# A change to a kernel

A Trainium2 kernel in raw Bass. Each change is traced through the code before it is run; then its result is given, and at the end why.

## The inputs

From the reference program:

~~~python
kernel_name = 'mk_vit_tower_d1_tok_img1024_r4_cdf952'
~~~

The reference program's inputs, by name, type and shape:

~~~text
x: float32 [16, 3, 256, 256]
L0_tok_scharr: float32 [2, 1, 3, 3]
L0_attn_W_dq: float32 [256, 64]
L0_attn_W_uq: float32 [64, 256]
L0_attn_W_dkv: float32 [256, 64]
L0_attn_W_uk: float32 [64, 256]
L0_attn_W_uv: float32 [64, 256]
L0_attn_W_o: float32 [256, 256]
L0_ffn_weight: float32 [256, 256]
~~~

## The kernel

This version passes the check below. Parts that the changes do not touch are left out, as marked.

~~~python
import concourse.bass as bass
from concourse import mybir
from contextlib import ExitStack
F32 = mybir.dt.float32
BF16 = mybir.dt.bfloat16
ALU = mybir.AluOpType
ACT = mybir.ActivationFunctionType
AX = mybir.AxisListType
P = 128
IMAGES = 16
CH = 3
S = 256
D = 256
T = S // P
DC = 64
H = 16
DK = D // H
GRAY = (0.2989, 0.587, 0.114)
EPS = 1e-5
TAPS = 3
FILTERS = 2
RB = 32
NB = S // RB
RI = RB + TAPS - 1
KC = TAPS * RI
FOOT = TAPS * RB
ROW_LOADS = TAPS + RI - RB
W2 = D + 2
PARTS = 3
SLOTS = 2 * PARTS
SLOTS_OF_PART = (slice(0, 5, 4), slice(1, 6, 4), slice(2, 4))
PRODUCTS = 6
FROM_Q = ((0, 0), (1, 0), (0, 2))
FROM_K = ((4, 1), (4, 1), (3, 1))
OPERAND_LOADS = len(FROM_Q) + len(FROM_K)
KQ = PRODUCTS * DK
BL = 32
STEPS = S // BL - 1
KB = KQ + STEPS
KM = KB + PARTS
G = 4
NG = H // G
HALF = H // T
VW = 32
NQ = S // VW
MASK = -3.0e38
SCALE = DK ** -0.5
FIRST = -4
LAST = IMAGES + 2
H_RING = 5
V_RING = 4
ST_RING = 3
ON_VECTOR = 2
def live(n):
    return 0 <= n < IMAGES
def upto(n):
    return min(max(n + 1, 0), IMAGES)
def head_of(g, i):
    return (g // 2) * HALF + g % 2 + 2 * i
def need(engine, semaphore, count):
    if count > 0:
        engine.wait_ge(semaphore, count)
def build(nc, x, scharr, w_dq, w_uq, w_dkv, w_uk, w_uv, w_o, w_ffn, out):
    gray_dram = nc.dram_tensor("gray_padded", [IMAGES, S + 2, W2], F32, kind="Internal").ap()
    parts_dram = nc.dram_tensor("qk_parts", [IMAGES, SLOTS, T, P, S], BF16, kind="Internal").ap()
    with ExitStack() as ctx:
        def sb(name, shape, dt=F32):
            return ctx.enter_context(nc.sbuf_tensor(name, shape, dt))
        def sem(name):
            return ctx.enter_context(nc.semaphore(name))
# ... lines 71 to 91 left out
        signs = sb("signs", [P, T, D])
# ... lines 93 to 130 left out
        bank = ctx.enter_context(nc.psum_tensor("bank", [P, 8, 512], F32))
# ... lines 132 to 145 left out
        ps_w = bank[:, 7, :].rearrange("p (c o) -> p c o", c=T)
# ... lines 147 to 154 left out
        out_in = sem("out_in")
# ... lines 156 to 163 left out
        signed = sem("signed")
        turned = sem("turned")
# ... lines 166 to 171 left out
        parts_out = [sem(f"parts_out{i}") for i in range(2)]
        third_out = [sem(f"third_out{i}") for i in range(2)]
# ... lines 174 to 180 left out
        abs_done = sem("abs_done")
# ... lines 182 to 190 left out
        xt_copied = sem("xt_copied")
        c_done = sem("c_done")
        c_copied = sem("c_copied")
        qk_done = sem("qk_done")
        v_done = sem("v_done")
        v_copied = sem("v_copied")
        part0_done = sem("part0_done")
        rest_done = sem("rest_done")
# ... lines 199 to 202 left out
        max_hi_done = sem("max_hi_done")
# ... lines 204 to 208 left out
        k1_done = sem("k1_done")
# ... lines 210 to 212 left out
        o_turned = sem("o_turned")
# ... lines 214 to 217 left out
        y_done = sem("y_done")
# ... lines 219 to 226 left out
        yt_copied = sem("yt_copied")
        ffn_done = sem("ffn_done")
        z_done = sem("z_done")
        block = ctx.enter_context(nc.Block())
        @block.sync
        def _(sp):
            def load_x(n):
                need(sp, gray_done, upto(n - 2))
                sp.dma_start(x_sb[:, n % 2, :, :, :],
                             x[n:n + 1].rearrange("a c (t p) w -> p (a c) t w", p=P)
                             ).then_inc(x_in[n % 2], 16)
# ... lines 238 to 258 left out
            def store_slots(n, slots, done):
                sp.dma_start(parts_dram[n:n + 1, slots].rearrange("a c t p s -> p (a c t) s"),
                             parts[:, n % 2, slots, :, :].rearrange("p c t s -> p (c t) s")).then_inc(done, 16)
            def store_parts(n):
                sp.wait_ge(part1_done, n + 1)
                for slots in (slice(0, 2), slice(4, 6)):
                    store_slots(n, slots, parts_out[n % 2])
            def store_third(n):
                sp.wait_ge(part2_done, n + 1)
                store_slots(n, SLOTS_OF_PART[2], third_out[n % 2])
            def load_operands(n, groups):
                slot = T * P * S
                for hf in range(T):
                    for j in groups:
                        for st, (first, stride) in ((q_st, FROM_Q[j]), (k_st, FROM_K[j])):
                            sp.dma_start(st[j * 2 * DK:(j + 1) * 2 * DK, n % ST_RING, hf, :, :],
                                         bass.AP(parts_dram.tensor, (n * SLOTS + first) * slot + hf * P * S,
                                                 [[HALF * S, DK], [stride * slot, 2], [1, HALF * S]])
                                         ).then_inc(st_in[n % ST_RING], 16)
            def load_early(n):
                sp.wait_ge(parts_out[n % 2], 2 * 16 * (n // 2 + 1))
                need(sp, k1_done, NG * (n - ST_RING + 1))
                load_operands(n, (0, 1))
            def load_late(n):
                sp.wait_ge(third_out[n % 2], 16 * (n // 2 + 1))
                load_operands(n, (2,))
            def store_z(n):
                need(sp, z_done, n + 1)
                sp.dma_start(out[n:n + 1].rearrange("a (t p) d -> p (a t) d", p=P),
                             z[:, n % 2, :, :]).then_inc(z_out[n % 2], 16)
            def load_taps():
                sp.dma_start(taps_row[:, :, :, :].rearrange("p f y x -> p (f y x)"),
# ... lines 291 to 297 left out
            def load_projections():
                sp.dma_start(w_c[:, :, 0:DC], w_dq.rearrange("(t p) c -> p t c", p=P)).then_inc(weights_in, 16)
                sp.dma_start(w_c[:, :, DC:2 * DC], w_dkv.rearrange("(t p) c -> p t c", p=P)
                             ).then_inc(weights_in, 16)
                sp.dma_start(raw_qk[0:DC, :], w_uq).then_inc(up_in, 16)
                sp.dma_start(raw_qk[DC:2 * DC, :], w_uk).then_inc(up_in, 16)
                sp.dma_start(w_v[DC:2 * DC, :], w_uv).then_inc(weights_in, 16)
            def load_outputs():
                sp.dma_start(raw_w[:, :, :], w_ffn.rearrange("(t p) i -> p t i", p=P)).then_inc(ffn_in, 16)
                sp.dma_start(w_out[:, :, :], w_o.rearrange("(t p) n -> p t n", p=P)).then_inc(out_in, 16)
            load_x(0)
            load_taps()
# ... lines 310 to 314 left out
            sp.dma_start(q_st[KQ:KB, :, :, :, :].rearrange("p n t h s -> p (n t h) s"),
                         steps_q[:, :].unsqueeze(1).to_broadcast([STEPS, ST_RING * H, S])).then_inc(steps_in, 16)
            sp.dma_start(k_st[KQ:KM, :, :, :, :].rearrange("p n t h s -> p (n t h) s"),
                         steps_k[:, :].unsqueeze(1).to_broadcast([STEPS + PARTS, ST_RING * H, S])
                         ).then_inc(steps_in, 16)
            for i in range(FIRST, LAST + 1):
                if live(i + 1):
                    store_parts(i + 1)
                    load_early(i + 1)
                    store_third(i + 1)
                    load_late(i + 1)
                if live(i - 3):
                    store_z(i - 3)
                if live(i + 5) and i > FIRST:
                    load_x(i + 5)
                if live(i + 4):
                    store_gray(i + 4)
                    load_rows(i + 4)
                if i == -4:
                    load_projections()
                if i == -3:
                    load_outputs()
            for s in range(2):
                sp.wait_ge(z_out[s], 16 * IMAGES // 2)
        @block.gpsimd
        def _(pool):
            def draw_diagonals():
                for dx in range(TAPS):
                    if dx:
# ... lines 344 to 377 left out
            def sum_edges(n):
                pool.wait_ge(abs_done, T * (n + 1))
                need(pool, y_done, upto(n - H_RING))
                need(pool, xn_done, T * upto(n - H_RING))
                pool.tensor_tensor(h_ring[:, n % H_RING, :, :], edge[:, :, 0, :], edge[:, :, 1, :],
                                   ALU.add).then_inc(h_done, 1)
            def scale_x(n):
                pool.wait_ge(mv_done, T * (n + 1))
                need(pool, xn_done, T * n)
                pool.tensor_scalar(var[:, :], mv[:, :, 1], EPS, None, ALU.add).then_inc(var_done, 1)
                pool.tensor_scalar(less[:, :], mv[:, :, 0], -1.0, None, ALU.mult).then_inc(less_done, 1)
                pool.wait_ge(var_done, n + 1)
                pool.tensor_tensor(rstd[:, :], var[:, :], power[:, :], ALU.pow).then_inc(rstd_done, 1)
                pool.wait_ge(rstd_done, n + 1)
                pool.wait_ge(less_done, n + 1)
                pool.tensor_tensor(shift[:, :], less[:, :], rstd[:, :], ALU.mult).then_inc(shift_done, 1)
            def scale_y(n):
                pool.wait_ge(mv2_done, T * (n + 1))
                need(pool, yn_done, T * n)
                pool.tensor_scalar(var2[:, :], mv2[:, :, 1], EPS, None, ALU.add).then_inc(var2_done, 1)
                pool.tensor_scalar(less2[:, :], mv2[:, :, 0], -1.0, None, ALU.mult).then_inc(less2_done, 1)
                pool.wait_ge(var2_done, n + 1)
                pool.tensor_tensor(rstd2[:, :], var2[:, :], power[:, :], ALU.pow).then_inc(rstd2_done, 1)
                pool.wait_ge(rstd2_done, n + 1)
                pool.wait_ge(less2_done, n + 1)
                pool.tensor_tensor(shift2[:, :], less2[:, :], rstd2[:, :], ALU.mult).then_inc(shift2_done, 1)
            def third_part(n):
                pool.wait_ge(part1_done, n + 1)
                pool.tensor_tensor(parts[:, n % 2, SLOTS_OF_PART[2], :, :], rest[:, :, :, :],
                                   parts[:, n % 2, SLOTS_OF_PART[1], :, :],
                                   ALU.subtract).then_inc(part2_done, 1)
# ... lines 409 to 423 left out
            def normalize(n, c):
                k = T * n + c + 1
                pool.wait_ge(recip_done, k)
                need(pool, at_done, k - T)
                pool.tensor_tensor(attn[:, c, :, :, :].rearrange("p q x d -> p x q d"), u[:, c, :, :, 0:DK],
                                   recip[:, c, :, :].unsqueeze(3).to_broadcast([P, 2, NQ, DK]),
                                   ALU.mult).then_inc(attn_done, 1)
# ... lines 431 to 445 left out
            pool.memset(v_ring[:, :, :, :, DK:VW], 1.0).then_inc(ones_set, 1)
            pool.wait_ge(drawn, 2 * TAPS + 4)
            pool.wait_ge(ones_set, 1)
            for i in range(FIRST, LAST + 1):
                if live(i - 1):
                    cut_max(i - 1, 1)
                if live(i + 2):
                    sum_edges(i + 2)
                    scale_x(i + 2)
                if live(i - 2):
                    normalize(i - 2, 1)
                if live(i + 1) and i + 1 >= ON_VECTOR:
                    third_part(i + 1)
                if live(i):
                    cut_max(i, 0)
                if live(i - 1):
                    normalize(i - 1, 0)
                if live(i - 2):
                    scale_y(i - 2)
        @block.scalar
        def _(act):
            def first_gray(n):
                act.wait_ge(x_in[n % 2], 16 * (n // 2 + 1))
                need(act, gray_out[n % 2], 16 * (n // 2))
                nc.scalar.activation(gray[:, n % 2, :, 1:D + 1], x_sb[:, n % 2, 0, :, :],
                                     ACT.Copy, scale=GRAY[0]).then_inc(red_done, 1)
            def both_edges(n):
                need(act, h_done, n)
                for t in range(T):
                    act.wait_ge(filters_done, T * n + t + 1)
                    nc.scalar.activation(edge[:, t, :, :], ps_edge[:, t, :, :], ACT.Abs).then_inc(abs_done, 1)
            def normalize_x(n):
                act.wait_ge(shift_done, n + 1)
                need(act, xt_done, n)
                for t in range(T):
                    nc.scalar.activation(xn[:, t, :], h_ring[:, n % H_RING, t, :], ACT.Identity,
                                         bias=shift[:, t:t + 1], scale=rstd[:, t:t + 1]).then_inc(xn_done, 1)
            def copy_xt(n):
                act.wait_ge(xt_done, n + 1)
                need(act, c_done, n)
                nc.scalar.copy(xn_t[:, :, :], ps_xt).then_inc(xt_copied, 1)
            def copy_c(n):
                act.wait_ge(c_done, n + 1)
                need(act, v_done, n)
                nc.scalar.copy(c_t[:, :], ps_c).then_inc(c_copied, 1)
            def first_part(n):
                need(act, parts_out[n % 2], 2 * 16 * (n // 2))
                need(act, third_out[n % 2], 16 * (n // 2))
                act.wait_ge(qk_done, n + 1)
                for i in (1, 0):
                    nc.scalar.copy(parts[:, n % 2, 4 * i, :, :], ps_qk[i]).then_inc(part0_done, 1)
            def second_part(n):
                act.wait_ge(rest_done, 2 * (n + 1))
                nc.scalar.copy(parts[:, n % 2, SLOTS_OF_PART[1], :, :], rest[:, :, :, :]).then_inc(part1_done, 1)
            def copy_v(n):
                act.wait_ge(v_done, n + 1)
                act.wait_ge(ones_set, 1)
                need(act, o_done, NG * upto(n - V_RING))
                nc.scalar.copy(v_ring[:, n % V_RING, :, :, 0:DK],
                               ps_v.rearrange("p t (h d) -> p t h d", d=DK)).then_inc(v_copied, 1)
            def copy_max_rows(n, hf):
                act.wait_ge(mt_done, 2 * n + hf + 1)
                need(act, row_in[0], 16 * (n + hf))
                need(act, row_in[1], 16 * n)
                nc.scalar.copy(top_rows[:, :], ps_mt[0:PARTS * HALF, 0:S]).then_inc(mt_copied, 1)
                act.wait_ge(mt_copied, 2 * n + hf + 1)
                act.dma_start(q_st[KB:KM, n % ST_RING, hf, :, :], top_rows[:, :]).then_inc(row_in[hf], 16)
            def exp_first(n, g):
                at = NG * n + g
                act.wait_ge(k0_done, at + 1)
                need(act, o_done, at - NG + 1)
                nc.scalar.activation(probs[:, g, :, 0:S].rearrange("p h (b s) -> p b h s", b=T), ps_k0, ACT.Exp, scale=SCALE).then_inc(exp0_done, 1)
            def exp_second(n, g):
                at = NG * n + g
                act.wait_ge(k1_done, at + 1)
                nc.scalar.activation(probs[:, g, :, S:S + P], ps_k1, ACT.Exp, scale=SCALE).then_inc(exp1_done, 1)
            def normalize_y(n):
                act.wait_ge(shift2_done, n + 1)
                need(act, yt_done, n)
                for t in range(T):
                    nc.scalar.activation(yn[:, t, :], y[:, n % 2, t, :], ACT.Identity,
                                         bias=shift2[:, t:t + 1], scale=rstd2[:, t:t + 1]).then_inc(yn_done, 1)
            def copy_yt(n):
                act.wait_ge(yt_done, n + 1)
                need(act, ffn_done, n)
                nc.scalar.copy(yn_t[:, :, :], ps_yt).then_inc(yt_copied, 1)
            act.wait_ge(warmed, 1)
            nc.scalar.activation(first[:, :], first[:, :], ACT.Copy)
            act.wait_ge(bordered, 1)
            for i in range(FIRST, LAST + 1):
                if live(i - 1):
                    exp_first(i - 1, 0)
                    exp_second(i - 1, 0)
                if live(i + 1):
                    second_part(i + 1)
                    copy_v(i + 1)
                if live(i - 1):
                    copy_max_rows(i - 1, 1)
                if live(i - 3):
                    copy_yt(i - 3)
                if live(i + 2):
                    normalize_x(i + 2)
                if live(i - 1):
                    exp_first(i - 1, 1)
                    exp_second(i - 1, 1)
                if live(i + 4):
                    first_gray(i + 4)
                if live(i + 2):
                    copy_xt(i + 2)
                if live(i - 1):
                    exp_first(i - 1, 2)
                    exp_second(i - 1, 2)
                if live(i):
                    copy_max_rows(i, 0)
                if live(i + 2):
                    copy_c(i + 2)
                if live(i - 1):
                    exp_first(i - 1, 3)
                    exp_second(i - 1, 3)
                if live(i + 2) and i < 0:
                    first_part(i + 2)
                if live(i + 3):
                    both_edges(i + 3)
                if live(i + 2) and i >= 0:
                    first_part(i + 2)
                if live(i - 2):
                    normalize_y(i - 2)
        @block.vector
        def _(dve):
            def make_band():
                dve.wait_ge(taps_in, (1 + RI - RB) * 16)
                for dx in range(TAPS):
                    shift_rows = slice(dx * RB, (dx + 1) * RB)
# ... lines 579 to 595 left out
            def make_up():
                dve.wait_ge(up_in, 2 * 16)
                nc.vector.tensor_copy(w_qk[:, :, :, :],
                                      raw_qk[:, :].rearrange("p (t h d) -> p t d h", t=T, d=DK)
                                      ).then_inc(up_ready, 1)
            def make_signs():
                dve.wait_ge(ffn_in, 16)
                nc.vector.tensor_scalar(above[:, :, :], raw_w[:, :, :], 0.0, None, ALU.is_gt).then_inc(compared, 1)
                dve.wait_ge(compared, 1)
                nc.vector.scalar_tensor_tensor(signs[:, :, :], raw_w[:, :, :], 0.0, above[:, :, :],
                                               ALU.is_lt, ALU.subtract).then_inc(signed, 1)
            def copy_signs():
                dve.wait_ge(turned, 1)
                nc.vector.tensor_scalar(w_sign[:, :, :], ps_w, -1.0, None, ALU.mult).then_inc(sign_ready, 1)
            def rest_of_gray(n):
                g = gray[:, n % 2, :, 1:D + 1]
                dve.wait_ge(red_done, n + 1)
                nc.vector.scalar_tensor_tensor(g, x_sb[:, n % 2, 1, :, :], GRAY[1], g,
                                               ALU.mult, ALU.add).then_inc(green_done, 1)
                dve.wait_ge(green_done, n + 1)
                nc.vector.scalar_tensor_tensor(g, x_sb[:, n % 2, 2, :, :], GRAY[2], g,
                                               ALU.mult, ALU.add).then_inc(gray_done, 1)
            def measure_h(n):
                dve.wait_ge(h_done, n + 1)
                for t in range(T):
                    nc.vector.bn_stats(stats[:, t, :], h_ring[:, n % H_RING, t, :]).then_inc(stats_done, 1)
                need(dve, shift_done, n)
                for t in range(T):
                    dve.wait_ge(stats_done, T * n + t + 1)
                    nc.vector.bn_aggr(mv[:, t, :], stats[:, t, :]).then_inc(mv_done, 1)
            def rest_of_parts(n):
                need(dve, part2_done, n)
                for k, i in enumerate((1, 0)):
                    dve.wait_ge(part0_done, 2 * n + k + 1)
                    nc.vector.tensor_tensor(rest[:, i, :, :], ps_qk[i], parts[:, n % 2, 4 * i, :, :],
                                            ALU.subtract).then_inc(rest_done, 1)
            def third_part(n):
                dve.wait_ge(part1_done, n + 1)
                nc.vector.tensor_tensor(parts[:, n % 2, SLOTS_OF_PART[2], :, :], rest[:, :, :, :],
                                        parts[:, n % 2, SLOTS_OF_PART[1], :, :],
                                        ALU.subtract).then_inc(part2_done, 1)
            def max_hi(n, g):
                if g % 2 == 0:
                    need(dve, cut[1], 2 * n - 1 + g // 2)
                dve.wait_ge(hi_done, NG * n + g + 1)
                nc.vector.tensor_reduce(top[:, 1, g // 2, :, g % 2], ps_hi.rearrange("p b h s -> p h b s"), AX.XY, ALU.max,
                                        negate=True).then_inc(max_hi_done, 1)
            def max_lo(n, g):
                dve.wait_ge(lo_done, NG * n + g + 1)
                nc.vector.tensor_reduce(top[:, 0, g // 2, :, g % 2], ps_lo, AX.X, ALU.max,
                                        negate=True).then_inc(max_lo_done, 1)
            def turn_values(n, g):
                c, x = g // 2, g % 2
                dve.wait_ge(o_done, NG * n + g + 1)
                need(dve, attn_done, T * (n - 1) + c + 1)
                nc.vector.transpose(u[:, c, x, :, :].rearrange("p q d -> p (q d)"), ps_o).then_inc(o_turned, 1)
            def invert(n, c):
                dve.wait_ge(o_turned, NG * n + 2 * c + 2)
                nc.vector.reciprocal(recip[:, c, :, :], u[:, c, :, :, DK]).then_inc(recip_done, 1)
            def turn_attn(n, c):
                dve.wait_ge(attn_done, T * n + c + 1)
                need(dve, proj_done, n - 1)
                nc.vector.transpose(a_t[:, n % 2, c, :],
                                    attn[:, c, :, :, :].rearrange("p q x d -> p (q x d)")).then_inc(at_done, 1)
            def add_y(n):
                dve.wait_ge(proj_done, n + 1)
                need(dve, yn_done, T * (n - 1))
                nc.vector.tensor_tensor(y[:, n % 2, :, :], ps_y, h_ring[:, n % H_RING, :, :],
                                        ALU.add).then_inc(y_done, 1)
                dve.wait_ge(y_done, n + 1)
                for t in range(T):
                    nc.vector.bn_stats(stats2[:, t, :], y[:, n % 2, t, :]).then_inc(stats2_done, 1)
                need(dve, shift2_done, n)
                for t in range(T):
                    dve.wait_ge(stats2_done, T * n + t + 1)
                    nc.vector.bn_aggr(mv2[:, t, :], stats2[:, t, :]).then_inc(mv2_done, 1)
            def add_z(n):
                dve.wait_ge(ffn_done, n + 1)
                need(dve, z_out[n % 2], 16 * (n // 2))
                nc.vector.tensor_tensor(z[:, n % 2, :, :], ps_z, y[:, n % 2, :, :], ALU.add).then_inc(z_done, 1)
            nc.vector.memset(first[:, :], 0.0).then_inc(warmed, 1)
            for i in range(FIRST, LAST + 1):
                if live(i + 1):
                    rest_of_parts(i + 1)
                    if i + 1 < ON_VECTOR:
                        third_part(i + 1)
                if live(i + 2) and i < 2:
                    measure_h(i + 2)
                if live(i):
                    max_hi(i, 0)
                if live(i - 2):
                    turn_values(i - 2, 3)
                    invert(i - 2, 1)
                if live(i + 2) and i >= 2:
                    measure_h(i + 2)
                if live(i):
                    max_lo(i, 0)
                if i == -2:
                    make_up()
                if i == -1:
                    make_signs()
                if live(i):
                    max_hi(i, 1)
                if live(i - 1):
                    turn_values(i - 1, 0)
                if live(i):
                    max_lo(i, 1)
                if live(i - 2):
                    turn_attn(i - 2, 1)
                if i == 0:
                    copy_signs()
                if live(i + 4):
                    rest_of_gray(i + 4)
                if i == -4:
                    make_band()
                if live(i - 3):
                    add_z(i - 3)
                if live(i):
                    max_hi(i, 2)
                if live(i - 1):
                    turn_values(i - 1, 1)
                    invert(i - 1, 0)
                if live(i):
                    max_lo(i, 2)
                if live(i - 2):
                    add_y(i - 2)
                if live(i):
                    max_hi(i, 3)
                if live(i - 1):
                    turn_values(i - 1, 2)
                    turn_attn(i - 1, 0)
                if live(i):
                    max_lo(i, 3)
        @block.tensor
        def _(pe):
            two = G // 2
            def turn(dst, src, done):
                for c in range(T):
                    for t in range(T):
                        last = nc.tensor.transpose(dst[:, c, t * P:(t + 1) * P],
                                                   src[:, t, c * P:(c + 1) * P], ident[:, :])
                last.then_inc(done, 1)
            def product(dst, src_t, w, done):
                for t in range(T):
                    for c in range(T):
                        last = nc.tensor.matmul(dst[:, t, :], src_t[:, c, t * P:(t + 1) * P], w[:, c, :],
                                                start=(c == 0), stop=(c == T - 1))
                last.then_inc(done, 1)
            def filters(n):
                pe.wait_ge(rows_in[n % 2], ROW_LOADS * 16 * (n // 2 + 1))
                need(pe, max_hi_done, NG * upto(n - 3))
                need(pe, abs_done, T * n)
                for t in range(T):
                    for f in range(FILTERS):
                        for b in range(P // RB):
                            last = nc.tensor.matmul(ps_edge[b * RB:(b + 1) * RB, t, f, :], band[0:KC, f, :],
                                                    rows[0:KC, n % 2, t * (P // RB) + b, :],
                                                    start=True, stop=True)
                    last.then_inc(filters_done, 1)
            def turn_x(n):
                pe.wait_ge(xn_done, T * (n + 1))
                need(pe, o_turned, NG * upto(n - 4) + (1 if live(n - 3) else 0))
                need(pe, rest_done, 2 * n)
                turn(ps_xt, xn, xt_done)
            def compress(n):
                pe.wait_ge(xt_copied, n + 1)
                need(pe, o_turned, NG * upto(n - 4) + (2 if live(n - 3) else 0))
                for c in range(T):
                    last = nc.tensor.matmul(ps_c, w_c[:, c, :], xn_t[:, c, :], start=(c == 0), stop=(c == T - 1))
                last.then_inc(c_done, 1)
            def expand_qk(n):
                pe.wait_ge(c_copied, n + 1)
                need(pe, o_turned, NG * upto(n - 4) + (3 if live(n - 3) else 0))
                need(pe, v_copied, upto(n - 1))
                need(pe, y_done, upto(n - 4))
                for t in range(T):
                    for i, low in ((0, 0), (1, DC)):
                        last = nc.tensor.matmul(ps_qk[i][:, t, :],
                                                w_qk[low:low + DC, t, :, :].rearrange("p d h -> p (d h)"),
                                                c_t[low:low + DC, :], start=True, stop=True)
                last.then_inc(qk_done, 1)
            def expand_v(n):
                pe.wait_ge(c_copied, n + 1)
                pe.wait_ge(rest_done, 2 * (n + 1))
                for t in range(T):
                    last = nc.tensor.matmul(ps_v[:, t, :], c_t[DC:2 * DC, t * P:(t + 1) * P], w_v[DC:2 * DC, :],
                                            start=True, stop=True)
                last.then_inc(v_done, 1)
# ... lines 784 to 789 left out
            def hi_scores(n, g):
                q = q_st[0:KB, n % ST_RING, g // 2, :, :]
                k = k_st[0:KB, n % ST_RING, g // 2, :, :]
                if g == 0:
                    pe.wait_ge(st_in[n % ST_RING], T * OPERAND_LOADS * 16 * (n // ST_RING + 1))
                need(pe, max_hi_done, NG * n + g)
                if g == 0:
                    need(pe, abs_done, T * upto(n + 2))
                for i in range(G):
                    hh = g % 2 + 2 * i
                    for b in range(T):
                        nc.tensor.matmul(ps_hi[:, b, i, :], q[:, hh, P:S], k[:, hh, b * P:(b + 1) * P],
                                         start=(i == 0), stop=(i == G - 1 and b == 0), skip_group_check=True)
                mask_blocks(ps_hi[:, 1, :, :], mask_qk, hi_done)
            def lo_scores(n, g):
                q = q_st[0:KB, n % ST_RING, g // 2, :, :]
                k = k_st[0:KB, n % ST_RING, g // 2, :, :]
                need(pe, max_lo_done, NG * n + g)
                for i in range(G):
                    hh = g % 2 + 2 * i
                    nc.tensor.matmul(ps_lo[:, i, :], q[:, hh, 0:P], k[:, hh, 0:P],
                                     start=(i == 0), stop=False, skip_group_check=True)
                mask_blocks(ps_lo, mask_qk, lo_done)
            def key_scores_first(n, g):
                q = q_st[0:KM, n % ST_RING, g // 2, :, :]
                k = k_st[0:KM, n % ST_RING, g // 2, :, :]
                if g % 2 == 0:
                    pe.wait_ge(row_in[g // 2], 16 * (n + 1))
                need(pe, exp0_done, NG * n + g)
                for i in range(G):
                    hh = g % 2 + 2 * i
                    for b in range(T):
                        nc.tensor.matmul(ps_k0[:, b, i, :], k[:, hh, 0:P], q[:, hh, b * P:(b + 1) * P],
                                         start=(i == 0), stop=(i == G - 1 and b == 1), skip_group_check=True)
                mask_blocks(ps_k0[:, 0, :, :], mask_kq, k0_done)
# ... lines 825 to 837 left out
            def values(n, g):
                at = NG * n + g
                if g == 0:
                    pe.wait_ge(v_copied, n + 1)
                pe.wait_ge(exp1_done, at + 1)
                need(pe, o_turned, at)
                if g == 0:
                    need(pe, yt_copied, upto(n - 2))
                if g == 1:
                    need(pe, xt_copied, upto(n + 3))
                if g == 2:
                    need(pe, c_copied, upto(n + 3))
                if g == 3:
                    need(pe, rest_done, 2 * upto(n + 3))
                for i in range(G):
                    nc.tensor.matmul(ps_o[i * VW:(i + 1) * VW, :], v_ring[:, n % V_RING, 0, head_of(g, i), :],
                                     probs[:, g, i, 0:S], start=True, stop=False, skip_group_check=True)
                for i in range(G):
                    last = nc.tensor.matmul(ps_o[i * VW:(i + 1) * VW, P:S],
                                            v_ring[:, n % V_RING, 1, head_of(g, i), :],
# ... lines 858 to 860 left out
            def turn_max(n, hf):
                pe.wait_ge(cut[3], 2 * n + hf + 1)
                if hf:
                    need(pe, exp1_done, NG * n + 1)
                else:
                    need(pe, exp1_done, NG * upto(n - 2) + (3 if live(n - 1) else 0))
                need(pe, mt_copied, 2 * n + hf)
                for t in range(T):
                    last = nc.tensor.transpose(ps_mt[0:PARTS * HALF, t * P:(t + 1) * P],
                                               top_parts[:, t, :, :].rearrange("p c h -> p (c h)"),
                                               ident_bf[:, :])
                last.then_inc(mt_done, 1)
            def project(n):
                pe.wait_ge(at_done, T * (n + 1))
                need(pe, z_done, upto(n - 1))
                need(pe, v_copied, upto(n + 3))
                product(ps_y, a_t[:, n % 2, :, :], w_out, proj_done)
            def turn_y(n):
                pe.wait_ge(yn_done, T * (n + 1))
                need(pe, o_turned, NG * upto(n + 1))
                turn(ps_yt, yn, yt_done)
            def feed_forward(n):
                pe.wait_ge(yt_copied, n + 1)
                need(pe, v_copied, upto(n + 4))
                product(ps_z, yn_t, w_sign, ffn_done)
            pe.wait_ge(drawn, 2 * TAPS + 4)
            pe.wait_ge(band_ready, 1)
            for i in range(FIRST, LAST + 1):
                if live(i - 1):
                    key_scores_first(i - 1, 0)
                    key_scores_second(i - 1, 0)
                if i == 0:
                    pe.wait_ge(steps_in, 32)
                if live(i):
                    hi_scores(i, 0)
                    lo_scores(i, 0)
                if live(i - 2):
                    values(i - 2, 3)
                if live(i + 1):
                    expand_v(i + 1)
                if live(i - 1):
                    turn_max(i - 1, 1)
                if live(i - 3):
                    turn_y(i - 3)
                if live(i - 1):
                    key_scores_first(i - 1, 1)
                    key_scores_second(i - 1, 1)
                if live(i):
                    hi_scores(i, 1)
                    lo_scores(i, 1)
                if live(i - 1):
                    values(i - 1, 0)
                if i == 0:
                    pe.wait_ge(signed, 1)
                    pe.wait_ge(v_copied, 2)
                    turn(ps_w, signs, turned)
                if live(i - 3):
                    feed_forward(i - 3)
                if live(i + 2):
                    turn_x(i + 2)
                if live(i - 1):
                    key_scores_first(i - 1, 2)
                    key_scores_second(i - 1, 2)
                if live(i):
                    hi_scores(i, 2)
                    lo_scores(i, 2)
                if live(i - 1):
                    values(i - 1, 1)
                if i == 2:
                    pe.wait_ge(out_in, 16)
                if live(i - 2):
                    project(i - 2)
                if live(i):
                    turn_max(i, 0)
                if i == -2:
                    pe.wait_ge(up_ready, 1)
                    pe.wait_ge(weights_in, 3 * 16)
                if live(i + 2):
                    compress(i + 2)
                if live(i - 1):
                    key_scores_first(i - 1, 3)
                    key_scores_second(i - 1, 3)
                if live(i):
                    hi_scores(i, 3)
                    lo_scores(i, 3)
                if live(i - 1):
                    values(i - 1, 2)
                if i == 0:
                    pe.wait_ge(sign_ready, 1)
                if live(i + 2) and i < 0:
                    expand_qk(i + 2)
                if live(i + 3):
                    filters(i + 3)
                if live(i + 2) and i >= 0:
                    expand_qk(i + 2)
_INS = ['x', 'L0_tok_scharr', 'L0_attn_W_dq', 'L0_attn_W_uq', 'L0_attn_W_dkv', 'L0_attn_W_uk',
        'L0_attn_W_uv', 'L0_attn_W_o', 'L0_ffn_weight']
def kernel(**inputs):
    import numpy as _np
    import concourse.bacc as _bacc
    from concourse import mybir as _mybir
# ... lines 962 to 964 left out
    for name in _INS:
        a = _np.ascontiguousarray(inputs[name])
        arrays[f"in_{name}"] = a
        args.append(nc.dram_tensor(f"in_{name}", a.shape, _mybir.dt.from_np(a.dtype), kind="ExternalInput").ap())
    out = nc.dram_tensor("out_dram", (IMAGES, S, D), F32, kind="ExternalOutput").ap()
# ... lines 970 to 973 left out
~~~

## The check

Each version is built for the chip and then run in the instruction-level simulator with its race detector on. The run must end, and the outputs must be finite and agree with the reference within bounds. A version can fail by a data race, a semaphore race, a deadlock, NaN or inf, wrong values, a read of memory that it has not written, or a refusal by the build. The simulator fills memory that was never written with NaN and refuses most reads of bytes that still belong to an earlier tile.

## Change 1, to the kernel above

~~~diff
--- before.py
+++ after.py
@@ -45,9 +45,9 @@
 NQ = S // VW
 MASK = -3.0e38
 SCALE = DK ** -0.5
-FIRST = -4
-LAST = IMAGES + 2
-H_RING = 5
+FIRST = -5
+LAST = IMAGES + 3
+H_RING = 6
 V_RING = 4
 ST_RING = 3
 ON_VECTOR = 2
@@ -266,22 +266,18 @@
             def store_third(n):
                 sp.wait_ge(part2_done, n + 1)
                 store_slots(n, SLOTS_OF_PART[2], third_out[n % 2])
-            def load_operands(n, groups):
+            def load_operands(n):
                 slot = T * P * S
+                sp.wait_ge(parts_out[n % 2], 2 * 16 * (n // 2 + 1))
+                sp.wait_ge(third_out[n % 2], 16 * (n // 2 + 1))
+                need(sp, k1_done, NG * (n - ST_RING + 1))
                 for hf in range(T):
-                    for j in groups:
+                    for j in range(len(FROM_Q)):
                         for st, (first, stride) in ((q_st, FROM_Q[j]), (k_st, FROM_K[j])):
                             sp.dma_start(st[j * 2 * DK:(j + 1) * 2 * DK, n % ST_RING, hf, :, :],
                                          bass.AP(parts_dram.tensor, (n * SLOTS + first) * slot + hf * P * S,
                                                  [[HALF * S, DK], [stride * slot, 2], [1, HALF * S]])
                                          ).then_inc(st_in[n % ST_RING], 16)
-            def load_early(n):
-                sp.wait_ge(parts_out[n % 2], 2 * 16 * (n // 2 + 1))
-                need(sp, k1_done, NG * (n - ST_RING + 1))
-                load_operands(n, (0, 1))
-            def load_late(n):
-                sp.wait_ge(third_out[n % 2], 16 * (n // 2 + 1))
-                load_operands(n, (2,))
             def store_z(n):
                 need(sp, z_done, n + 1)
                 sp.dma_start(out[n:n + 1].rearrange("a (t p) d -> p (a t) d", p=P),
@@ -319,21 +315,22 @@
                          ).then_inc(steps_in, 16)
             for i in range(FIRST, LAST + 1):
                 if live(i + 1):
-                    store_parts(i + 1)
-                    load_early(i + 1)
-                    store_third(i + 1)
-                    load_late(i + 1)
-                if live(i - 3):
-                    store_z(i - 3)
-                if live(i + 5) and i > FIRST:
-                    load_x(i + 5)
+                    load_operands(i + 1)
                 if live(i + 4):
                     store_gray(i + 4)
+                if live(i + 6) and i > FIRST:
+                    load_x(i + 6)
+                if live(i + 4):
                     load_rows(i + 4)
                 if i == -4:
                     load_projections()
                 if i == -3:
                     load_outputs()
+                if live(i - 4):
+                    store_z(i - 4)
+                if live(i + 2):
+                    store_parts(i + 2)
+                    store_third(i + 2)
             for s in range(2):
                 sp.wait_ge(z_out[s], 16 * IMAGES // 2)
         @block.gpsimd
@@ -449,19 +446,19 @@
             for i in range(FIRST, LAST + 1):
                 if live(i - 1):
                     cut_max(i - 1, 1)
-                if live(i + 2):
-                    sum_edges(i + 2)
-                    scale_x(i + 2)
                 if live(i - 2):
                     normalize(i - 2, 1)
-                if live(i + 1) and i + 1 >= ON_VECTOR:
-                    third_part(i + 1)
+                if live(i - 3):
+                    scale_y(i - 3)
                 if live(i):
                     cut_max(i, 0)
+                if live(i + 3):
+                    sum_edges(i + 3)
+                    scale_x(i + 3)
                 if live(i - 1):
                     normalize(i - 1, 0)
-                if live(i - 2):
-                    scale_y(i - 2)
+                if live(i + 2) and i + 2 >= ON_VECTOR:
+                    third_part(i + 2)
         @block.scalar
         def _(act):
             def first_gray(n):
@@ -536,40 +533,39 @@
                 if live(i - 1):
                     exp_first(i - 1, 0)
                     exp_second(i - 1, 0)
-                if live(i + 1):
-                    second_part(i + 1)
-                    copy_v(i + 1)
-                if live(i - 1):
                     copy_max_rows(i - 1, 1)
-                if live(i - 3):
-                    copy_yt(i - 3)
                 if live(i + 2):
-                    normalize_x(i + 2)
+                    copy_c(i + 2)
                 if live(i - 1):
                     exp_first(i - 1, 1)
                     exp_second(i - 1, 1)
-                if live(i + 4):
-                    first_gray(i + 4)
-                if live(i + 2):
-                    copy_xt(i + 2)
-                if live(i - 1):
-                    exp_first(i - 1, 2)
-                    exp_second(i - 1, 2)
-                if live(i):
-                    copy_max_rows(i, 0)
-                if live(i + 2):
-                    copy_c(i + 2)
-                if live(i - 1):
-                    exp_first(i - 1, 3)
-                    exp_second(i - 1, 3)
+                if live(i - 3):
+                    normalize_y(i - 3)
                 if live(i + 2) and i < 0:
                     first_part(i + 2)
                 if live(i + 3):
                     both_edges(i + 3)
                 if live(i + 2) and i >= 0:
                     first_part(i + 2)
-                if live(i - 2):
-                    normalize_y(i - 2)
+                if live(i - 1):
+                    exp_first(i - 1, 2)
+                    exp_second(i - 1, 2)
+                if live(i + 2):
+                    second_part(i + 2)
+                    copy_v(i + 2)
+                if live(i - 3):
+                    copy_yt(i - 3)
+                if live(i):
+                    copy_max_rows(i, 0)
+                if live(i + 3):
+                    normalize_x(i + 3)
+                if live(i - 1):
+                    exp_first(i - 1, 3)
+                    exp_second(i - 1, 3)
+                if live(i + 5):
+                    first_gray(i + 5)
+                if live(i + 3):
+                    copy_xt(i + 3)
         @block.vector
         def _(dve):
             def make_band():
@@ -675,25 +671,25 @@
                 nc.vector.tensor_tensor(z[:, n % 2, :, :], ps_z, y[:, n % 2, :, :], ALU.add).then_inc(z_done, 1)
             nc.vector.memset(first[:, :], 0.0).then_inc(warmed, 1)
             for i in range(FIRST, LAST + 1):
-                if live(i + 1):
-                    rest_of_parts(i + 1)
-                    if i + 1 < ON_VECTOR:
-                        third_part(i + 1)
-                if live(i + 2) and i < 2:
-                    measure_h(i + 2)
+                if live(i - 3):
+                    add_y(i - 3)
                 if live(i):
                     max_hi(i, 0)
                 if live(i - 2):
                     turn_values(i - 2, 3)
                     invert(i - 2, 1)
-                if live(i + 2) and i >= 2:
-                    measure_h(i + 2)
                 if live(i):
                     max_lo(i, 0)
+                if live(i + 4):
+                    rest_of_gray(i + 4)
+                if i == -4:
+                    make_band()
                 if i == -2:
                     make_up()
                 if i == -1:
                     make_signs()
+                if live(i - 4):
+                    add_z(i - 4)
                 if live(i):
                     max_hi(i, 1)
                 if live(i - 1):
@@ -702,30 +698,28 @@
                     max_lo(i, 1)
                 if live(i - 2):
                     turn_attn(i - 2, 1)
+                if live(i + 2):
+                    rest_of_parts(i + 2)
+                    if i + 2 < ON_VECTOR:
+                        third_part(i + 2)
+                if live(i):
+                    max_hi(i, 2)
+                if live(i - 1):
+                    turn_values(i - 1, 1)
+                    invert(i - 1, 0)
+                if live(i):
+                    max_lo(i, 2)
+                if live(i + 3):
+                    measure_h(i + 3)
+                if live(i):
+                    max_hi(i, 3)
+                if live(i - 1):
+                    turn_values(i - 1, 2)
+                    turn_attn(i - 1, 0)
+                if live(i):
+                    max_lo(i, 3)
                 if i == 0:
                     copy_signs()
-                if live(i + 4):
-                    rest_of_gray(i + 4)
-                if i == -4:
-                    make_band()
-                if live(i - 3):
-                    add_z(i - 3)
-                if live(i):
-                    max_hi(i, 2)
-                if live(i - 1):
-                    turn_values(i - 1, 1)
-                    invert(i - 1, 0)
-                if live(i):
-                    max_lo(i, 2)
-                if live(i - 2):
-                    add_y(i - 2)
-                if live(i):
-                    max_hi(i, 3)
-                if live(i - 1):
-                    turn_values(i - 1, 2)
-                    turn_attn(i - 1, 0)
-                if live(i):
-                    max_lo(i, 3)
         @block.tensor
         def _(pe):
             two = G // 2
@@ -743,7 +737,7 @@
                 last.then_inc(done, 1)
             def filters(n):
                 pe.wait_ge(rows_in[n % 2], ROW_LOADS * 16 * (n // 2 + 1))
-                need(pe, max_hi_done, NG * upto(n - 3))
+                need(pe, max_hi_done, NG * upto(n - 4) + (2 if live(n - 3) else 0))
                 need(pe, abs_done, T * n)
                 for t in range(T):
                     for f in range(FILTERS):
@@ -754,20 +748,22 @@
                     last.then_inc(filters_done, 1)
             def turn_x(n):
                 pe.wait_ge(xn_done, T * (n + 1))
-                need(pe, o_turned, NG * upto(n - 4) + (1 if live(n - 3) else 0))
+                need(pe, o_turned, NG * upto(n - 5) + (3 if live(n - 4) else 0))
                 need(pe, rest_done, 2 * n)
+                need(pe, yt_copied, upto(n - 6))
                 turn(ps_xt, xn, xt_done)
             def compress(n):
                 pe.wait_ge(xt_copied, n + 1)
-                need(pe, o_turned, NG * upto(n - 4) + (2 if live(n - 3) else 0))
+                need(pe, o_turned, NG * upto(n - 4))
                 for c in range(T):
                     last = nc.tensor.matmul(ps_c, w_c[:, c, :], xn_t[:, c, :], start=(c == 0), stop=(c == T - 1))
                 last.then_inc(c_done, 1)
             def expand_qk(n):
                 pe.wait_ge(c_copied, n + 1)
-                need(pe, o_turned, NG * upto(n - 4) + (3 if live(n - 3) else 0))
+                need(pe, o_turned, NG * upto(n - 4) + (1 if live(n - 3) else 0))
                 need(pe, v_copied, upto(n - 1))
-                need(pe, y_done, upto(n - 4))
+                need(pe, y_done, upto(n - 5))
+                need(pe, z_done, upto(n - 6))
                 for t in range(T):
                     for i, low in ((0, 0), (1, DC)):
                         last = nc.tensor.matmul(ps_qk[i][:, t, :],
@@ -793,8 +789,8 @@
                 if g == 0:
                     pe.wait_ge(st_in[n % ST_RING], T * OPERAND_LOADS * 16 * (n // ST_RING + 1))
                 need(pe, max_hi_done, NG * n + g)
-                if g == 0:
-                    need(pe, abs_done, T * upto(n + 2))
+                if g in (0, 2):
+                    need(pe, abs_done, T * upto(n + (3 if g else 2)))
                 for i in range(G):
                     hh = g % 2 + 2 * i
                     for b in range(T):
@@ -842,13 +838,13 @@
                 pe.wait_ge(exp1_done, at + 1)
                 need(pe, o_turned, at)
                 if g == 0:
+                    need(pe, c_copied, upto(n + 3))
+                if g == 1:
+                    need(pe, rest_done, 2 * upto(n + 3))
+                if g == 2:
                     need(pe, yt_copied, upto(n - 2))
-                if g == 1:
-                    need(pe, xt_copied, upto(n + 3))
-                if g == 2:
-                    need(pe, c_copied, upto(n + 3))
                 if g == 3:
-                    need(pe, rest_done, 2 * upto(n + 3))
+                    need(pe, xt_copied, upto(n + 4))
                 for i in range(G):
                     nc.tensor.matmul(ps_o[i * VW:(i + 1) * VW, :], v_ring[:, n % V_RING, 0, head_of(g, i), :],
                                      probs[:, g, i, 0:S], start=True, stop=False, skip_group_check=True)
@@ -872,16 +868,18 @@
                 last.then_inc(mt_done, 1)
             def project(n):
                 pe.wait_ge(at_done, T * (n + 1))
-                need(pe, z_done, upto(n - 1))
-                need(pe, v_copied, upto(n + 3))
+                need(pe, z_done, upto(n - 2))
+                need(pe, v_copied, upto(n + 4))
                 product(ps_y, a_t[:, n % 2, :, :], w_out, proj_done)
             def turn_y(n):
                 pe.wait_ge(yn_done, T * (n + 1))
-                need(pe, o_turned, NG * upto(n + 1))
+                need(pe, o_turned, NG * upto(n + 1) + (2 if live(n + 2) else 0))
+                need(pe, rest_done, 2 * upto(n + 5))
                 turn(ps_yt, yn, yt_done)
             def feed_forward(n):
                 pe.wait_ge(yt_copied, n + 1)
-                need(pe, v_copied, upto(n + 4))
+                need(pe, y_done, upto(n + 1))
+                need(pe, z_done, n)
                 product(ps_z, yn_t, w_sign, ffn_done)
             pe.wait_ge(drawn, 2 * TAPS + 4)
             pe.wait_ge(band_ready, 1)
@@ -896,56 +894,24 @@
                     lo_scores(i, 0)
                 if live(i - 2):
                     values(i - 2, 3)
-                if live(i + 1):
-                    expand_v(i + 1)
                 if live(i - 1):
                     turn_max(i - 1, 1)
-                if live(i - 3):
-                    turn_y(i - 3)
-                if live(i - 1):
-                    key_scores_first(i - 1, 1)
-                    key_scores_second(i - 1, 1)
-                if live(i):
-                    hi_scores(i, 1)
-                    lo_scores(i, 1)
-                if live(i - 1):
-                    values(i - 1, 0)
-                if i == 0:
-                    pe.wait_ge(signed, 1)
-                    pe.wait_ge(v_copied, 2)
-                    turn(ps_w, signs, turned)
-                if live(i - 3):
-                    feed_forward(i - 3)
-                if live(i + 2):
-                    turn_x(i + 2)
-                if live(i - 1):
-                    key_scores_first(i - 1, 2)
-                    key_scores_second(i - 1, 2)
-                if live(i):
-                    hi_scores(i, 2)
-                    lo_scores(i, 2)
-                if live(i - 1):
-                    values(i - 1, 1)
-                if i == 2:
-                    pe.wait_ge(out_in, 16)
-                if live(i - 2):
-                    project(i - 2)
-                if live(i):
-                    turn_max(i, 0)
+                if live(i - 4):
+                    feed_forward(i - 4)
                 if i == -2:
                     pe.wait_ge(up_ready, 1)
                     pe.wait_ge(weights_in, 3 * 16)
                 if live(i + 2):
                     compress(i + 2)
                 if live(i - 1):
-                    key_scores_first(i - 1, 3)
-                    key_scores_second(i - 1, 3)
-                if live(i):
-                    hi_scores(i, 3)
-                    lo_scores(i, 3)
-                if live(i - 1):
-                    values(i - 1, 2)
-                if i == 0:
+                    key_scores_first(i - 1, 1)
+                    key_scores_second(i - 1, 1)
+                if live(i):
+                    hi_scores(i, 1)
+                    lo_scores(i, 1)
+                if live(i - 1):
+                    values(i - 1, 0)
+                if i == 1:
                     pe.wait_ge(sign_ready, 1)
                 if live(i + 2) and i < 0:
                     expand_qk(i + 2)
@@ -953,6 +919,38 @@
                     filters(i + 3)
                 if live(i + 2) and i >= 0:
                     expand_qk(i + 2)
+                if live(i - 1):
+                    key_scores_first(i - 1, 2)
+                    key_scores_second(i - 1, 2)
+                if live(i):
+                    hi_scores(i, 2)
+                    lo_scores(i, 2)
+                if live(i - 1):
+                    values(i - 1, 1)
+                if live(i):
+                    turn_max(i, 0)
+                if live(i + 2):
+                    expand_v(i + 2)
+                if live(i - 3):
+                    turn_y(i - 3)
+                if live(i - 1):
+                    key_scores_first(i - 1, 3)
+                    key_scores_second(i - 1, 3)
+                if live(i):
+                    hi_scores(i, 3)
+                    lo_scores(i, 3)
+                if live(i - 1):
+                    values(i - 1, 2)
+                if i == 0:
+                    pe.wait_ge(signed, 1)
+                    pe.wait_ge(v_copied, 3)
+                    turn(ps_w, signs, turned)
+                if i == 2:
+                    pe.wait_ge(out_in, 16)
+                if live(i - 2):
+                    project(i - 2)
+                if live(i + 3):
+                    turn_x(i + 3)
 _INS = ['x', 'L0_tok_scharr', 'L0_attn_W_dq', 'L0_attn_W_uq', 'L0_attn_W_dkv', 'L0_attn_W_uk',
         'L0_attn_W_uv', 'L0_attn_W_o', 'L0_ffn_weight']
 def kernel(**inputs):
~~~

### Trace

1. Hunks in order.
 - Constants: `FIRST` -5, `LAST` 19, `H_RING` 6, so `h_ring` has one slot more.
 - SP: `load_operands` merges its two halves. It runs first in a trip. `store_parts` and `store_third` move to image i+2 at the end, `store_z` to i-4, `load_x` to i+6.
 - Pool: `sum_edges`/`scale_x` at i+3, `third_part` at i+2, `scale_y` at i-3.
 - ACT, DVE: reordered; `first_gray` at i+5, x path at i+3, qk/v at i+2, y at i-3, z at i-4.
 - PE: reordered, with new or moved counts on `max_hi_done`, `o_turned`, `yt_copied`, `y_done`, `z_done`, `rest_done`, `v_copied`, `abs_done`, `c_copied`, `xt_copied`.

2. Omitted lines: most PSUM views are left out, as are `cut_max`, `load_rows`, `store_gray`, `key_scores_second` and part of `values`. The old waits imply sharing: `ps_edge` with `ps_hi`; `ps_mt` with `ps_k1`; `ps_o`, `ps_xt`, `ps_c`, one `ps_qk` and `ps_yt` in one bank (call it A); `ps_v`, the other `ps_qk`, `ps_y`, `ps_z` and `ps_w` in bank 7. The Trainium skill's PSUM page says two engines on one bank and quadrant collide, even at different addresses, so each handover needs a wait.

3. Bank A on PE in trip i: values(i-2,3), compress(i+2), values(i-1,0), expand_qk(i+2), values(i-1,1), turn_y(i-3), values(i-1,2), turn_x(i+3). At i=6:
 - values(4,3) waits `xt_copied` upto(8)=9, which is copy_xt(8) from trip 5.
 - compress(8) waits `o_turned` 4*upto(4)=20, which includes image 4, group 3.
 - values(5,0) waits `c_copied` 9, image 8.
 - expand_qk(8) waits 4*5+1=21, image 5, group 0.
 - values(5,1) waits `rest_done` 18, image 8.
 - turn_y(3) waits 4*5+2=22 and `rest_done` 18.
 - values(5,2) waits `yt_copied` upto(3)=4.
 - turn_x(9) waits 4*5+3=23, `yt_copied` 4 and `rest_done` 18.
 Every neighbour is covered by its exact count.

4. Do the ends of bank A break this? For turn_y(14) at i=17, live(16) is false and upto(15)=16 gives 64, which turn_values(15,3) of the same trip supplies. Trip 18 repeats 64 for image 15. At i=17 values(15,3) waits `xt_copied` 16, the final total. In turn_x(0) every optional count is zero. No count exceeds its supply.

5. Bank 7 runs feed_forward(i-4), expand_qk(i+2), expand_v(i+2), project(i-2). At i=6:
 - feed_forward(2) waits `y_done` 4, add_y(3), whose project ran in trip 5.
 - expand_qk(8) waits `z_done` upto(2)=3 and `y_done` upto(3)=4.
 - expand_v(8) waits `rest_done` 18.
 - project(4) waits `v_copied` upto(8)=9.
 feed_forward loses its `v_copied` wait; project(3), whose result `y_done` 4 reports, already waited for v(7).

6. `ps_w` in that bank: the turn is at i=0 after expand_v(2), with `v_copied` 3. copy_signs is last in DVE trip 0. The next bank-7 writer is expand_qk(3) at i=1, behind `pe.wait_ge(sign_ready, 1)`; project and feed_forward are not live until 2 and 4. Closed.

7. Filters now sit between hi groups 1 and 2. filters(9) at i=6 waits `max_hi_done` 4*upto(5)+2=26, groups 0 and 1 of image 6. hi_scores(6,2) waits `abs_done` 2*upto(9)=20, both halves of image 9. Group 0 of image 7 asks for 20 again. At i=-3, filters(0) waits for nothing from hi. The two engines are separated both ways.

8. `ps_mt`: turn_max(i-1,1) follows key group 0 with `exp1_done` 4n+1. turn_max(i,0) follows group 2 with 4(n-1)+3. Both stay between the same key groups as before, and ACT still copies the max rows before exp groups 1 and 3. The return wait lies in `key_scores_second`, an omitted body.

9. Rings:
 - `h_ring`: sum_edges(n) at trip n-3 waits `y_done` upto(n-6), and add_y(n-6) opens the same DVE trip. The `xn_done` wait covers the other reader.
 - `v_ring`: copy_v(i+2) reuses slot i-2 after `o_done` 4*(i-1), through values(i-2,3), early in that trip.
 - `y` has two slots. add_y(i-3) reuses the slot of i-5, whose add_z ran a trip earlier and is covered by the `z_done` wait of project(i-3) behind `proj_done`, and whose normalize is covered by `yn_done`.
 - `q_st`: load_operands(i+1) waits `k1_done` 4*(i-1), all of image i-2.

10. Could the DMA semaphores be met by other increments? store_parts(n) is issued in trip n-2, and load_operands(n) waits 32*(n//2+1) in trip n-1. store_parts(n+2) comes later on SP, in trip n. The same holds for `third_out`. On `st_in`, load n+3 follows PE's use of image n through `k1_done`. On `x_in`, load_x(i+6) needs `gray_done` for i+4, after first_gray(i+4) passed its wait. Only complete counts are used, as the Trainium skill's DMA page requires.

11. Prologue: skipping load_x(1) at `i > FIRST` still skips image 1, now at i=-5. The old loop skipped image 1 as well, so its load lies in the unchanged omitted prologue. At i=-4 SP loads image 2 after gray 0. first_gray(0) runs at -5, rest_of_gray(0) and load_rows(0) at -4, filters(0) through turn_x(0) at -3, expand_qk(0) at -2. make_up at -2 precedes rest_of_parts(0), and up_in was issued at -4.

12. Deadlock, trip i≥0. ACT's normalize_y(i-3) needs scale_y, which needs add_y(i-3) at the DVE head and project(i-3) from the trip before. DVE blocks in rest_of_parts(i+2) on first_part, which follows both_edges on ACT; PE's filters and expand_qk ask only for DVE work already ahead: max_hi(i,1), turn_values(i-1,0), add_z. ACT's copy_v waits expand_v behind turn_max(i,0), which needs exp group 2, already issued, and cut_max(i,0). normalize_x(i+3) waits measure_h(i+3) after max_lo(i,2); PE's group 2 is past by then. PE's turn_x waits normalize_x and turn_values(i-1,2), both reachable. No cycle.

13. For i<0, DVE's third_part(0) waits second_part(0), which follows both_edges(1) on ACT. PE runs expand_qk(0), then filters(1), whose rows came at -3. It drains. At i=19 feed_forward(15), add_z(15) and store_z(15) complete the 16 images, and SP's final waits of 128 are met.

14. Space and legality: `h_ring` grows by 2*256*4=2048 bytes per partition; the total cannot be formed from the printed lines. No new operand forms appear, and Pool touches only SBUF in its printed moved calls.

15. No fault found. The riskiest new access is the filters' write into the hi banks in the middle of an image; `need(pe, abs_done, T * upto(n + (3 if g else 2)))` with the 4i+2 wait closes it. What remains is the omitted waits and the omitted PSUM map. Forecast: it should pass.

Verdict before the run: it passes the check (chance of passing: 85 in 100).

### Result

The version passed the check.

## Why change 1 passed

A near version failed with a data race:

~~~text
PsumBankConflict: PSUM bank conflict (core 0): PE WRITE(bank) and the earlier DVE READ(bank) both use PSUM bank 7, partitions 0-31, and nothing orders them: the earlier instruction is DVE instruction #496 and engine PE is only synchronized with DVE instructions through #495.
Prior Instruction I-3655 : DVE TensorTensor wait:S[z_out0]>=112 out=[dt.float32@z_set:[[1024, 128], [1, 512]]] in=[dt.float32@bank_set+3584:[[4096, 128], [1, 512]], dt.float32@y_set:[[1024, 128], [1, 512]]] op=AluOpType.add  update:S[z_done]++1
[cut]
~~~

From that version to this one:

~~~diff
--- before.py
+++ after.py
@@ -542,8 +542,10 @@
                 if live(i - 3):
                     normalize_y(i - 3)
-                if live(i + 2):
+                if live(i + 2) and i < 0:
                     first_part(i + 2)
                 if live(i + 3):
                     both_edges(i + 3)
+                if live(i + 2) and i >= 0:
+                    first_part(i + 2)
                 if live(i - 1):
                     exp_first(i - 1, 2)
@@ -878,4 +880,5 @@
                 pe.wait_ge(yt_copied, n + 1)
                 need(pe, y_done, upto(n + 1))
+                need(pe, z_done, n)
                 product(ps_z, yn_t, w_sign, ffn_done)
             pe.wait_ge(drawn, 2 * TAPS + 4)
@@ -892,4 +895,8 @@
                 if live(i - 2):
                     values(i - 2, 3)
+                if live(i - 1):
+                    turn_max(i - 1, 1)
+                if live(i - 4):
+                    feed_forward(i - 4)
                 if i == -2:
                     pe.wait_ge(up_ready, 1)
@@ -897,8 +904,4 @@
                 if live(i + 2):
                     compress(i + 2)
-                if live(i - 4):
-                    feed_forward(i - 4)
-                if live(i - 1):
-                    turn_max(i - 1, 1)
                 if live(i - 1):
                     key_scores_first(i - 1, 1)
@@ -911,8 +914,10 @@
                 if i == 1:
                     pe.wait_ge(sign_ready, 1)
-                if live(i + 2):
+                if live(i + 2) and i < 0:
                     expand_qk(i + 2)
                 if live(i + 3):
                     filters(i + 3)
+                if live(i + 2) and i >= 0:
+                    expand_qk(i + 2)
                 if live(i - 1):
                     key_scores_first(i - 1, 2)
@@ -923,10 +928,10 @@
                 if live(i - 1):
                     values(i - 1, 1)
+                if live(i):
+                    turn_max(i, 0)
                 if live(i + 2):
                     expand_v(i + 2)
                 if live(i - 3):
                     turn_y(i - 3)
-                if live(i):
-                    turn_max(i, 0)
                 if live(i - 1):
                     key_scores_first(i - 1, 3)
~~~

The tightest place is the tail of bank 7. `feed_forward` writes `ps_z` over the result that `add_z` of the image before still reads. For images 1 to 14, `need(pe, y_done, upto(n + 1))` happens to cover that read: add_y(n+1) opens the DVE trip after the one holding add_z(n-1). At n=15 the count caps at upto(16)=16, which is add_y(15), in DVE trip 18. add_z(14) runs later in that same trip, so only `need(pe, z_done, n)`, asking for 15, covers it.

The near version lacks that line. Its message shows a DVE add at offset 3584 = 7*512 (bank 7) that waits `z_out0` >= 112 = 16*7, so n=14: add_z(14). The PE instruction is cut off; likely it is the first matmul of feed_forward(15). "Synchronized through #495" fits the last `bn_aggr` of add_y(15), which reaches PE through `yn_done` and `yt_copied`; #496 follows it directly.

The deciding rule is the message's bank check. The PSUM page agrees that engines sharing a bank and quadrant must be ordered. The passing run reports no unordered pair in the simulator; the chip was not run.

The trace in hindsight. The forecast was right, but its bank 7 argument is incomplete. Step 5 checks i=6, where `y_done` 4 already covers add_z(1), and never cites `need(pe, z_done, n)`. Step 13 visits feed_forward(15) for completion only, so the one trip that needs the line is not closed. Step 15 names the filters as riskiest; the near run failed at bank 7.

Step 12 is false in "ask only for DVE work already ahead: max_hi(i,1), turn_values(i-1,0), add_z": expand_qk(i+2) also asks `y_done` upto(i-3)=i-2 in steady state, add_y(i-3), which is also ahead, so no cycle arises.

Steps 2, 8 and 11 lean on left-out lines: the bank map, `key_scores_second` and the prologue load. The pass settles these for the simulator.

To carry over. When a pipeline change leaves a PSUM handover covered by a count on a later image, recompute it at the last image, where a cap such as `upto` can stop it covering the read.
